# A change to a kernel

A Trainium2 kernel in Tile for eight cores. Each change is traced through the code before it is run; then its result is given, and at the end why.

## The inputs

From the reference program:

~~~python
kernel_name = 'mk_macaron_d2_jaxref_r8_83d8ac'
~~~

The reference program's inputs, by name, type and shape, before any split over the cores:

~~~text
L0_attn_x: bfloat16 [16, 512, 128]
L0_attn_Wq: bfloat16 [128, 128]
L0_attn_bq: bfloat16 [128]
L0_attn_Wk: bfloat16 [128, 128]
L0_attn_bk: bfloat16 [128]
L0_attn_Wv: bfloat16 [128, 128]
L0_attn_bv: bfloat16 [128]
L0_attn_Wo: bfloat16 [128, 128]
L0_attn_bo: bfloat16 [128]
L0_ffn_router_w: bfloat16 [128, 8]
L0_ffn_w1: bfloat16 [8, 128, 256]
L0_ffn_w3: bfloat16 [8, 128, 256]
L0_ffn_w2: bfloat16 [8, 256, 128]
L1_attn_ln_w: bfloat16 [128]
L1_attn_ln_b: bfloat16 [128]
L1_attn_W_qkv: bfloat16 [128, 384]
L1_attn_b_qkv: bfloat16 [384]
L1_attn_W_proj: bfloat16 [128, 128]
L1_attn_b_proj: bfloat16 [128]
L1_ffn_Wg: bfloat16 [128, 8]
L1_ffn_bg: bfloat16 [8]
L1_ffn_W1: bfloat16 [8, 128, 512]
L1_ffn_b1: bfloat16 [8, 512]
L1_ffn_W2: bfloat16 [8, 512, 128]
L1_ffn_b2: bfloat16 [8, 128]
~~~

## The kernel

This version passes the check below. Lines that stand in the diff are not repeated here, as marked.

~~~python
import concourse.bass as bass
import concourse.tile as tile
from concourse import mybir
BF = mybir.dt.bfloat16
HF = mybir.dt.float16
F32 = mybir.dt.float32
AF = mybir.ActivationFunctionType
OP = mybir.AluOpType
AX = mybir.AxisListType
P = 128
NB = 2
NT = 4
T = 512
E = 8
EPS = 1e-5
SCALE = 1.0 / (8.0 ** 0.5)
# ... lines 17 to 25 stand in the diff
        cp = ctx.enter_context(tc.sbuf_pool(name="consts", bufs=1))
# ... lines 27 to 33 stand in the diff
        rw = cp.tile([P, E], BF, name="rw")
        w1 = cp.tile([P, E, 256], BF, name="w1")
        w3 = cp.tile([P, E, 256], BF, name="w3")
        w2 = cp.tile([P, E, 2, P], BF, name="w2")
        def ldx(b):
            SY.dma_start(out=xb[:, b * NT:(b + 1) * NT, :],
                         in_=ins["L0_attn_x"][b].rearrange("(p t) h -> p t h", t=NT))
        ldx(0)
        SY.dma_start(out=rw[:], in_=ins["L0_ffn_router_w"][:, :])
        for (a, z) in ((0, 2), (2, 8)):
            SY.dma_start(out=w1[:, a:z], in_=ins["L0_ffn_w1"][a:z].rearrange("e h f -> h e f"))
            SY.dma_start(out=w3[:, a:z], in_=ins["L0_ffn_w3"][a:z].rearrange("e h f -> h e f"))
            SY.dma_start(out=w2[:, a:z], in_=ins["L0_ffn_w2"][a:z].rearrange("e (f c) h -> f e c h", f=P))
            if a == 0:
                ldx(1)
        wraw = cp.tile([P, 4, P], BF, name="wraw")
        bcols = cp.tile([P, 6], BF, name="bcols")
# ... lines 51 to 83 stand in the diff
        ident = cp.tile([P, P], BF, name="ident")
        G.memset(ident[:], 0.0)
# ... lines 86 to 141 stand in the diff
            ex = sm.tile([P, NT, E], F32, name="ex")
            V.scalar_tensor_tensor(ex[:], th[:], 1.0, den[:], OP.add, OP.mult)
            em = sm.tile([P, NT, E], F32, name="em")
            V.tensor_tensor(em[:], ex[:], msk[:], OP.mult)
            s2 = sm.tile([P, NT], F32, name="s2")
            V.tensor_reduce(s2[:], em[:], AX.X, OP.add)
            if eps:
                s8 = sm.tile([P, NT], F32, name="s8")
                V.tensor_reduce(s8[:], ex[:], AX.X, OP.add)
                V.scalar_tensor_tensor(s2[:], s8[:], eps, s2[:], OP.mult, OP.add)
            r2 = sm.tile([P, NT], F32, name="r2")
            V.reciprocal(r2[:], s2[:])
            comb = sm.tile([P, NT, E], F32, name="comb")
# ... lines 155 to 345 stand in the diff
        wk1 = cp.tile([P, P], HF, name="wk1")
        wv0 = cp.tile([P, P], BF, name="wv0")
        wo0 = cp.tile([P, P], BF, name="wo0")
        wv1 = cp.tile([P, P], HF, name="wv1")
        bc32 = cp.tile([P, 6], F32, name="bc32")
# ... lines 351 to 422 stand in the diff
~~~

## The check

Each version is built for the chip and then run in the instruction-level simulator with its race detector on. The run must end, and the outputs must be finite and agree with the reference within bounds. A version can fail by a data race, a semaphore race, a deadlock, NaN or inf, wrong values, a read of memory that it has not written, or a refusal by the build. The simulator fills memory that was never written with NaN and refuses most reads of bytes that still belong to an earlier tile. Tile gives a tile its slot at its first write; tiles of one tag take their slots in the order in which the code first writes them, while other ready work may be reordered; a deadlock over slots is found when the kernel is built. The race detector takes semaphore waits and drains, with what follows from them, as order. Queue order serves between TensorE's matmuls and transposes, except in the row-tile case below; on another engine it does not order a compute instruction's write after an earlier compute instruction's read, whatever the distance. It also counts as data races, when nothing orders them, two engines on one PSUM bank and 32-partition quadrant, reads included; two matmuls from different row tiles of one tiling mode into one bank and quadrant; and two Pool instructions in which different Q7 cores both read or both write the same 16 partitions, the cores being counted from each operand's start partition. A wait on an engine's compute instruction covers its earlier compute instructions. Most reads of SBUF or PSUM bytes last written under another tensor's name are refused, padding included.

## Change 1, to the kernel above

~~~diff
--- before.py
+++ after.py
@@ -17,9 +17,41 @@
 SHIFT1 = 30.0
 def input_shard_spec():
     return {"L0_attn_x": (("core_a", "core_b", "hbm"), None, None)}
+class Pipeline:
+    def __init__(self):
+        self.now = 0
+        self.items = []
+        self.bg = []
+    def at(self, delay, fn):
+        self.items.append((self.now + delay, delay, len(self.items), fn))
+    def tick(self, steps=1):
+        due = sorted((i for i in self.items if i[0] <= self.now), key=lambda i: i[:3])
+        self.items = [i for i in self.items if i[0] > self.now]
+        for i in due:
+            i[3]()
+        for _ in range(steps):
+            self.step()
+        self.now += 1
+    def step(self):
+        while self.bg:
+            ready, gen = self.bg[0]
+            if not ready():
+                return
+            if next(gen, self) is not self:
+                return
+            self.bg.pop(0)
+    def drain_bg(self):
+        while self.bg:
+            if not self.bg[0][0]():
+                self.tick(0)
+            self.step()
+    def flush(self):
+        while self.items:
+            self.tick(0)
 def kernel(tc, ins, outs):
     nc = tc.nc
     V, S, G, PE, SY = nc.vector, nc.scalar, nc.gpsimd, nc.tensor, nc.sync
+    ET = mybir.EngineType
     from contextlib import ExitStack
     ctx = ExitStack()
     with ctx:
@@ -27,7 +59,7 @@
         wk = ctx.enter_context(tc.sbuf_pool(name="work", bufs=3))
         sm = ctx.enter_context(tc.sbuf_pool(name="small", bufs=4))
         pp = ctx.enter_context(tc.sbuf_pool(name="probs", bufs=4))
-        ps = ctx.enter_context(tc.psum_pool(name="mm", bufs=2))
+        pmm = ctx.enter_context(tc.psum_pool(name="mm", bufs=1))
         py = ctx.enter_context(tc.psum_pool(name="y", bufs=2))
         pm = ctx.enter_context(tc.psum_pool(name="misc", bufs=2))
         xb = cp.tile([P, NB * NT, P], BF, name="xb")
@@ -51,33 +83,24 @@
         wqkv1 = cp.tile([P, 3 * P], BF, name="wqkv1")
         wproj1 = cp.tile([P, P], BF, name="wproj1")
         bob = cp.tile([P, 2, P], BF, name="bob")
-        wg = cp.tile([P, E], BF, name="wg")
-        bgb = cp.tile([P, E], BF, name="bgb")
-        W1 = cp.tile([P, E, 512], BF, name="W1")
-        b1r = cp.tile([E, T], BF, name="b1r")
+        b2 = cp.tile([E, P], BF, name="b2")
+        wgx = cp.tile([P, E], BF, name="wgx")
+        wgb = cp.tile([P, E], BF, name="wgb")
+        W1x = cp.tile([P, E, 512], BF, name="W1x")
+        W1b = cp.tile([P, E, 512], BF, name="W1b")
         W2 = cp.tile([P, E, 4, P], BF, name="W2")
-        def load_late():
-            for a in range(0, E, 4):
-                SY.dma_start(out=W1[:, a:a + 4], in_=ins["L1_ffn_W1"][a:a + 4].rearrange("e h f -> h e f"))
-                SY.dma_start(out=W2[:, a:a + 4], in_=ins["L1_ffn_W2"][a:a + 4].rearrange("e (f c) h -> f e c h", f=P))
-        b2 = cp.tile([E, P], BF, name="b2")
-        def load_mid():
-            for i, n in enumerate(("Wq", "Wk", "Wv", "Wo")):
-                SY.dma_start(out=wraw[:, i, :], in_=ins["L0_attn_" + n][:, :])
-            colsrc = [ins["L0_attn_bq"], ins["L0_attn_bv"],
-                      ins["L1_attn_b_qkv"][0:128], ins["L1_attn_b_qkv"][256:384],
-                      ins["L1_attn_ln_w"], ins["L1_attn_ln_b"]]
-            with nc.allow_non_contiguous_dma(reason="bias columns"):
-                for i, s_ in enumerate(colsrc):
-                    SY.dma_start(out=bcols[:, i:i + 1], in_=s_.rearrange("(p o) -> p o", o=1))
-            SY.dma_start(out=wqkv1[:], in_=ins["L1_attn_W_qkv"][:, :])
-            SY.dma_start(out=wproj1[:], in_=ins["L1_attn_W_proj"][:, :])
-            SY.dma_start(out=bob[:, 0, :], in_=ins["L0_attn_bo"][:].partition_broadcast(P))
-            SY.dma_start(out=bob[:, 1, :], in_=ins["L1_attn_b_proj"][:].partition_broadcast(P))
-            SY.dma_start(out=wg[:], in_=ins["L1_ffn_Wg"][:, :])
-            SY.dma_start(out=bgb[:], in_=ins["L1_ffn_bg"][:].partition_broadcast(P))
-            SY.dma_start(out=b1r[:], in_=ins["L1_ffn_b1"][:, :])
-            SY.dma_start(out=b2[:], in_=ins["L1_ffn_b2"][:, :])
+        for i, n in enumerate(("Wq", "Wk", "Wv", "Wo")):
+            SY.dma_start(out=wraw[:, i, :], in_=ins["L0_attn_" + n][:, :])
+        colsrc = [ins["L0_attn_bq"], ins["L0_attn_bv"],
+                  ins["L1_attn_b_qkv"][0:128], ins["L1_attn_b_qkv"][256:384],
+                  ins["L1_attn_ln_w"], ins["L1_attn_ln_b"]]
+        with nc.allow_non_contiguous_dma(reason="bias columns"):
+            for i, s_ in enumerate(colsrc):
+                SY.dma_start(out=bcols[:, i:i + 1], in_=s_.rearrange("(p o) -> p o", o=1))
+        SY.dma_start(out=bob[:, 0, :], in_=ins["L0_attn_bo"][:].partition_broadcast(P))
+        SY.dma_start(out=bob[:, 1, :], in_=ins["L1_attn_b_proj"][:].partition_broadcast(P))
+        SY.dma_start(out=wqkv1[:], in_=ins["L1_attn_W_qkv"][:, :])
+        SY.dma_start(out=wproj1[:], in_=ins["L1_attn_W_proj"][:, :])
         S.preload_act_table_set("silu_and_others")
         mhalf = cp.tile([P, 8], F32, name="mhalf")
         G.memset(mhalf[:], -0.5)
@@ -86,56 +109,79 @@
         G.affine_select(out=ident[:], in_=ident[:], compare_op=OP.not_equal, fill=1.0, base=0,
                         pattern=[[-1, P]], channel_multiplier=1)
         identh = cp.tile([P, P], HF, name="identh")
+        sel = cp.tile([E, E, P], BF, name="sel")
+        V.memset(sel[:], 0.0)
         V.tensor_copy(identh[:], ident[:])
-        sel = cp.tile([E, E, P], BF, name="sel")
-        G.memset(sel[:], 0.0)
-        G.affine_select(out=sel[:], in_=sel[:], compare_op=OP.not_equal, fill=1.0, base=0,
-                        pattern=[[-1, E], [0, P]], channel_multiplier=1)
         onesz = cp.tile([P, 160], HF, name="onesz")
-        vz = [cp.tile([P, NT * 4, 160], HF, name="vz%d" % i) for i in range(NB)]
+        vzb = [cp.tile([P, NT * 4, 160], HF, name="vzb%d" % i) for i in range(NB)]
+        wgh = cp.tile([P, E], HF, name="wgh")
+        W1 = cp.tile([P, E, 512], HF, name="W1")
+        mmt = [pmm.tile([P, 2, T], F32, name="mm%d" % i) for i in range(2)]
+        cnt = [0]
+        def bank():
+            i = cnt[0]
+            cnt[0] += 1
+            return mmt[i // 2 % 2][:, i % 2, :]
+        def pair():
+            cnt[0] += cnt[0] % 2
+            i = cnt[0]
+            cnt[0] += 2
+            return mmt[i // 2 % 2]
         def mm1(out, lhsT, rhs, start=True, stop=True, **kw):
             PE.matmul(out, lhsT, rhs, start=start, stop=stop, **kw)
-        def stats(src, nm):
+        pl = Pipeline()
+        def stats(src, res):
             st = sm.tile([P, NT, 6], F32, name="st")
             mv = sm.tile([P, NT, 2], F32, name="mv")
+            ve = sm.tile([P, NT], F32, name="ve")
+            rstd = sm.tile([P, NT], F32, name="rstd")
             for t in range(NT):
                 V.bn_stats(st[:, t, :], src[:, t, :])
                 V.bn_aggr(mv[:, t, :], st[:, t, :])
-            ve = sm.tile([P, NT], F32, name="ve")
+                if t == 1:
+                    yield
             V.tensor_scalar(ve[:], mv[:, :, 1], EPS, None, OP.add)
-            rstd = sm.tile([P, NT], F32, name="rstd")
             G.tensor_tensor(rstd[:], ve[:], mhalf[:, 0:NT], OP.pow)
-            return mv, rstd
-        def normT(src, mv, rs, natural=False):
+            yield
+            res += [mv, rstd]
+        def normT(src, mv, rs, res, natural=False, const=False, act=False):
             xn = wk.tile([P, NT, P], HF, name="xn")
             tp = pm.tile([P, NT, P], HF, name="tp", tag="misc")
-            xT = wk.tile([P, T], HF, name="xT")
+            xT = wk.tile([P, T], HF, name="xT", bufs=4)
             for t in range(NT):
                 V.tensor_scalar(xn[:, t, :], src[:, t, :], mv[:, t, 0:1], rs[:, t:t + 1], OP.subtract, OP.mult)
+            if const:
+                V.memset(xn[:, :, P - 1:P], 1.0)
+            yield
+            for t in range(NT):
                 PE.transpose(tp[:, t, :], xn[:, t, :], identh[:])
-            if natural:
-                V.tensor_copy(xT[:].rearrange("h (p t) -> h t p", t=NT), tp[:])
+            yield
+            o, i = (xT[:].rearrange("h (p t) -> h t p", t=NT), tp[:]) if natural else \
+                (xT[:], tp[:].rearrange("p t q -> p (t q)"))
+            if act:
+                S.activation(o, i, AF.Copy)
             else:
-                V.tensor_copy(xT[:], tp[:].rearrange("p t q -> p (t q)"))
-            return xT
-        def route(xT, wr, bias, eps):
+                V.tensor_copy(o, i)
+            yield
+            res.append(xT)
+        def route(xT, wr, eps, res):
             lp = pm.tile([P, NT, E], F32, name="lp", tag="misc")
             for t in range(NT):
                 mm1(lp[:, t, :], xT[:, t * P:(t + 1) * P], wr[:])
+            yield
             l = sm.tile([P, NT, E], F32, name="l")
-            if bias is None:
-                V.tensor_copy(l[:], lp[:])
-            else:
-                V.tensor_tensor(l[:], lp[:], bias[:].unsqueeze(1).to_broadcast([P, NT, E]), OP.add)
+            V.tensor_copy(l[:], lp[:])
             m8 = sm.tile([P, NT, E], F32, name="m8")
             for t in range(NT):
                 V.max(m8[:, t, :], l[:, t, :])
             d = sm.tile([P, NT, E], F32, name="d")
             V.tensor_tensor(d[:], l[:], m8[:, :, 0:1].to_broadcast([P, NT, E]), OP.subtract)
             th = sm.tile([P, NT, E], F32, name="th")
-            S.activation(th[:], d[:], AF.Tanh, scale=0.5)
             msk = sm.tile([P, NT, E], F32, name="msk")
             V.tensor_tensor(msk[:], l[:], m8[:, :, 1:2].to_broadcast([P, NT, E]), OP.is_ge)
+            yield
+            S.activation(th[:], d[:], AF.Tanh, scale=0.5)
+            yield
             den = sm.tile([P, NT, E], F32, name="den")
             V.tensor_scalar(den[:], th[:], -1.0, 1.0, OP.mult, OP.add)
             V.reciprocal(den[:], den[:])
@@ -155,191 +201,228 @@
             V.scalar_tensor_tensor(comb[:], em[:], 0.5, r2[:].unsqueeze(2).to_broadcast([P, NT, E]), OP.mult, OP.mult)
             cb = sm.tile([P, NT, E], HF, name="cb")
             V.tensor_copy(cb[:], comb[:])
+            yield
             ctp = pm.tile([E, NT, P], HF, name="ctp", tag="misc")
             for t in range(NT):
                 PE.transpose(ctp[:, t, :], cb[:, t, :], identh[:])
+            yield
             cT = sm.tile([E, T], HF, name="cT")
             V.tensor_copy(cT[:], ctp[:].rearrange("p t q -> p (t q)"))
-            return comb, cT
-        def ffn0_pre(xin):
-            mv, rs = stats(xin, "f0")
-            xT = normT(xin, mv, rs)
-            comb, cT = route(xT, rw, None, 0.0)
-            return xT, cT
-        def ffn0(xin, xout, pre):
-            xT, cT = pre
+            yield
+            res += [comb, cT]
+        def gate(xT, cT, e, direct):
+            bc = pm.tile([P, T], F32, name="bc", tag="misc")
+            mm1(bc[:], sel[:, e, :], cT[:])
+            xw = wk.tile([P, T], HF, name="xw", bufs=5)
+            if direct:
+                V.tensor_tensor(xw[:], bc[:], xT[:], OP.mult)
+            else:
+                cbc = wk.tile([P, T], HF, name="cbc")
+                S.activation(cbc[:], bc[:], AF.Copy)
+                G.tensor_tensor(xw[:], cbc[:], xT[:], OP.mult)
+            return xw
+        def ffn0_pre(xin, res, act=False):
+            r = []
+            yield from stats(xin, r)
+            yield from normT(xin, r[0], r[1], r, act=act)
+            xT = r[2]
+            yield from route(xT, rw, 0.0, r)
+            res += [xT, r[4], {e: gate(xT, r[4], e, True) for e in range(2)}]
+            yield
+        def ffn0(xin, xout, pre, done):
+            xT, cT, xw = pre
             y = py.tile([P, NT, P], F32, name="y", tag="y")
             for e in range(E):
-                xw = wk.tile([P, T], HF, name="xw")
-                bc = pm.tile([P, T], F32, name="bc", tag="misc")
-                mm1(bc[:], sel[:, e, :], cT[:])
-                if e < 2:
-                    V.tensor_tensor(xw[:], bc[:], xT[:], OP.mult)
-                else:
-                    cbc = wk.tile([P, T], HF, name="cbc")
-                    S.activation(cbc[:], bc[:], AF.Copy)
-                    G.tensor_tensor(xw[:], cbc[:], xT[:], OP.mult)
                 for fc in range(2):
-                    gu = ps.tile([P, 2, T], F32, name="gu", tag="mm")
-                    g, u = gu[:, 0, :], gu[:, 1, :]
+                    g = bank()
                     mm1(g, w1[:, e].rearrange("h (f c) -> h c f", c=2)[:, fc, :], xT[:])
-                    mm1(u, w3[:, e].rearrange("h (f c) -> h c f", c=2)[:, fc, :], xw[:])
-                    sg = wk.tile([P, T], HF, name="sg")
+                    sg = wk.tile([P, T], HF, name="sg", bufs=4)
                     S.activation(sg[:], g, AF.Silu)
-                    h = wk.tile([P, T], HF, name="h")
-                    V.tensor_tensor(h[:], u, sg[:], OP.mult)
-                    for t in range(NT):
-                        mm1(y[:, t, :], h[:, t * P:(t + 1) * P], w2[:, e, fc, :],
-                            start=(e == 0 and fc == 0 and t == 0), stop=(e == E - 1 and fc == 1),
-                            skip_group_check=True)
-            V.tensor_tensor(xout[:], y[:], xin[:], OP.add)
-        def ffn1_pre(x):
-            mv, rs = stats(x, "f1")
-            xT = normT(x, mv, rs)
-            comb, cT = route(xT, wg, bgb, 1e-8)
+                    if fc == 0 and e + 2 < E:
+                        xw[e + 2] = gate(xT, cT, e + 2, False)
+                    def up(e=e, fc=fc, sg=sg):
+                        u = bank()
+                        mm1(u, w3[:, e].rearrange("h (f c) -> h c f", c=2)[:, fc, :], xw[e][:])
+                        h = wk.tile([P, T], HF, name="h", bufs=5)
+                        V.tensor_tensor(h[:], u, sg[:], OP.mult)
+                        def down():
+                            for t in range(NT):
+                                mm1(y[:, t, :], h[:, t * P:(t + 1) * P], w2[:, e, fc, :],
+                                    start=(e == 0 and fc == 0 and t == 0), stop=(e == E - 1 and fc == 1),
+                                    skip_group_check=True)
+                            if e == E - 1 and fc == 1:
+                                V.tensor_tensor(xout[:], y[:], xin[:], OP.add)
+                                done()
+                        pl.at(2, down)
+                    pl.at(1, up)
+                    yield
+        def ffn1_pre(x, res):
+            r = []
+            yield from stats(x, r)
+            yield from normT(x, r[0], r[1], r, const=True)
+            yield from route(r[2], wgh, 1e-8, r)
             yb = pm.tile([P, NT, P], F32, name="yb", tag="misc")
             for t in range(NT):
-                mm1(yb[:, t, :], cT[:, t * P:(t + 1) * P], b2[:])
+                mm1(yb[:, t, :], r[4][:, t * P:(t + 1) * P], b2[:])
+            yield
             V.tensor_tensor(x[:], yb[:], x[:], OP.add)
-            return xT, comb
-        def ffn1(x, pre, out_bf=None):
+            res += [r[2], r[3]]
+        def ffn1(x, pre, done, out_bf=None):
             xT, comb = pre
             for e in range(E):
-                h = wk.tile([P, 4, T], HF, name="h1")
+                ys = []
                 for fh in range(2):
-                    g = ps.tile([P, 2, T], F32, name="g1", tag="mm")
+                    g = pair()
                     for c in range(2):
-                        fc = fh * 2 + c
-                        mm1(g[:, c, :], W1[:, e].rearrange("h (f c) -> h c f", c=4)[:, fc, :], xT[:])
-                        S.activation(h[:, fc, :], g[:, c, :], AF.Gelu_apprx_tanh, bias=b1c[:, e * 4 + fc:e * 4 + fc + 1])
-                y = py.tile([P, NT, P], F32, name="y1", tag="y")
-                for t in range(NT):
-                    for fc in range(4):
-                        mm1(y[:, t, :], h[:, fc, t * P:(t + 1) * P], W2[:, e, fc, :], start=fc == 0, stop=fc == 3)
-                for t in range(NT):
-                    dst = x if (out_bf is None or e < E - 1) else out_bf
-                    V.scalar_tensor_tensor(dst[:, t, :], y[:, t, :], comb[:, t, e:e + 1], x[:, t, :], OP.mult, OP.add)
-        def qkv(zT, wq, wk_, wv, L, b):
+                        mm1(g[:, c, :], W1[:, e].rearrange("h (f c) -> h c f", c=4)[:, fh * 2 + c, :], xT[:])
+                    h = wk.tile([P, 2, T], HF, name="h1", bufs=4)
+                    S.activation(h[:], g[:], AF.Gelu_apprx_tanh)
+                    def down(e=e, fh=fh, h=h, ys=ys):
+                        if fh == 0:
+                            ys.append(py.tile([P, NT, P], F32, name="y1", tag="y"))
+                        y = ys[0]
+                        for t in range(NT):
+                            for c in range(2):
+                                mm1(y[:, t, :], h[:, c, t * P:(t + 1) * P], W2[:, e, fh * 2 + c, :],
+                                    start=fh == 0 and t == 0 and c == 0, stop=fh == 1 and c == 1,
+                                    skip_group_check=True)
+                        if fh == 1:
+                            dst = x if (out_bf is None or e < E - 1) else out_bf
+                            for t in range(NT):
+                                V.scalar_tensor_tensor(dst[:, t, :], y[:, t, :], comb[:, t, e:e + 1], x[:, t, :],
+                                                       OP.mult, OP.add)
+                            if e == E - 1:
+                                done()
+                    pl.at(2, down)
+                    yield
+        def qkv(zT, wq, wk_, wv, L, b, res):
             QT = wk.tile([P, 4, T], HF, name="QT", bufs=2)
             KT = wk.tile([P, T], HF, name="KT", bufs=2)
             qa = wk.tile([P, T], HF, name="qa", bufs=2)
             p = pm.tile([P, T], F32, name="qp", tag="misc")
             mm1(p[:], wq[:], zT[:])
+            yield
             V.tensor_scalar(qa[:], p[:], bt[:, 2 * L:2 * L + 1], None, OP.add)
             p = pm.tile([P, T], F32, name="kp", tag="misc")
             mm1(p[:], wk_[:], zT[:])
-            V.tensor_copy(KT[:], p[:])
             for s in range(4):
                 V.tensor_scalar(QT[:, s, :], qa[:], ms[:, s:s + 1], None, OP.mult)
+            yield
+            V.tensor_copy(KT[:], p[:])
             vp = pm.tile([P, NT, P], F32, name="vp", tag="misc")
             for t in range(NT):
                 mm1(vp[:, t, :], zT[:, t * P:(t + 1) * P], wv)
-            Vz = vz[b]
+            yield
+            Vz = vzb[b]
             V.tensor_copy(Vz[:].rearrange("p t (s w) -> p (t s) w", w=40)[:, :, 0:8],
                           vp[:].rearrange("p t (h d) -> p (t h) d", d=8))
-            return QT, KT, Vz
-        def av(O, Z, Vz, s, kt, rhs, cols, first, last):
+            res += [QT, KT, Vz]
+        def av(acc, lhs, s, kt, rhs, cols, first, last):
             for j in range(4):
-                r = slice(32 * j, 32 * j + 32)
-                mm1(O[r, cols], Vz[:, kt * 4 + j, 32 * s:32 * s + 32], rhs(j), start=first, stop=last,
+                mm1(acc[32 * j:32 * j + 32, cols], lhs(kt * 4 + j, s), rhs(j), start=first, stop=last,
                     skip_group_check=True)
-            for j in range(4):
-                r = slice(32 * j, 32 * j + 32)
-                mm1(Z[r, cols], onesz[:, 32 * s:32 * s + 32], rhs(j), start=first, stop=last,
-                    skip_group_check=True)
-        def proj(O, Z, wo, x, natural=False):
+        def ones_l(kj, s):
+            return onesz[:, 32 * s:32 * s + 32]
+        def proj(O, Z, wo, x, done, natural=False):
             r = wk.tile([P, T], F32, name="r", bufs=2)
             V.reciprocal(r[:], Z[:])
             oT = wk.tile([P, T], HF, name="oT", bufs=2)
             V.tensor_tensor(oT[:], O[:], r[:], OP.mult)
-            y = pm.tile([P, NT, P], F32, name="yo", tag="misc")
-            for t in range(NT):
-                l = oT[:].rearrange("c (p t) -> c t p", t=NT)[:, t, :] if natural else oT[:, t * P:(t + 1) * P]
-                mm1(y[:, t, :], l, wo)
-            V.tensor_tensor(x[:], y[:], x[:], OP.add)
-        def attn0_pre(x, b):
-            mv, rs = stats(x, "a0")
-            zT = normT(x, mv, rs, natural=True)
+            def fin():
+                y = pm.tile([P, NT, P], F32, name="yo", tag="misc")
+                for t in range(NT):
+                    l = oT[:].rearrange("c (p t) -> c t p", t=NT)[:, t, :] if natural else oT[:, t * P:(t + 1) * P]
+                    mm1(y[:, t, :], l, wo)
+                V.tensor_tensor(x[:], y[:], x[:], OP.add)
+                done()
+            pl.at(2, fin)
+        def attn0_pre(x, b, res, act=False):
+            r = []
+            yield from stats(x, r)
+            yield from normT(x, r[0], r[1], r, natural=True, act=act)
             G.tensor_tensor(x[:], x[:], bout[:, 0:1, :].to_broadcast([P, NT, P]), OP.add)
-            return qkv(zT, wq0, wk0, wv0[:], 0, b)
-        def attn0(x, pre):
+            yield from qkv(r[2], wq0, wk0, wv0[:], 0, b, res)
+        def attn0(x, pre, done):
             QT, KT, Vz = pre
             O = py.tile([P, T], F32, name="O", tag="y")
             Z = py.tile([P, T], F32, name="Z", tag="y")
-            todo = []
             for s in range(4):
                 for kp in range(2):
                     Pb = pp.tile([P, 4, 2, 160], BF, name="p0", tag="p0")
-                    w2_ = 160 if kp == 0 else 128
+                    ws = (160, 160 if kp == 0 else 128)
                     for jj in range(2):
-                        g = ps.tile([P, 2, T], F32, name="s0", tag="mm")
-                        for kk, w_ in ((0, 160), (1, w2_)):
+                        g = pair()
+                        for kk in range(2):
                             kt = kp * 2 + kk
                             for c in range(2):
                                 r = slice(64 * jj + 32 * c, 64 * jj + 32 * c + 32)
-                                mm1(g[:, c, kk * 160:kk * 160 + w_], KT[r, kt * P:(kt + 1) * P],
-                                    QT[r, s, kt * P:kt * P + w_])
-                        w_ = 160 + w2_
+                                mm1(g[:, c, kk * 160:kk * 160 + ws[kk]], KT[r, kt * P:(kt + 1) * P],
+                                    QT[r, s, kt * P:kt * P + ws[kk]])
+                        w_ = sum(ws)
                         S.activation(Pb[:, 2 * jj:2 * jj + 2].rearrange("p j k q -> p j (k q)")[:, :, 0:w_],
                                      g[:, :, 0:w_], AF.Exp, scale=SCALE)
-                    if kp == 0:
-                        V.tensor_tensor(Pb[:], Pb[:], mask[:].unsqueeze(1).unsqueeze(1).to_broadcast([P, 4, 2, 160]),
-                                        OP.mult)
-                    else:
-                        for kk, w_ in ((0, 160), (1, 128)):
-                            d = Pb[:, :, kk, 0:w_]
-                            V.tensor_tensor(d, d, mask[:, 0:w_].unsqueeze(1).to_broadcast([P, 4, w_]), OP.mult)
-                    def unit(s=s, kp=kp, Pb=Pb, w2_=w2_):
-                        for kk, w_ in ((0, 160), (1, w2_)):
-                            kt = kp * 2 + kk
-                            av(O, Z, Vz, s, kt, lambda j: Pb[:, j, kk, 0:w_], slice(kt * P, kt * P + w_),
-                               s == 0 and kt == 0, s == 3 and kt == 3)
-                    todo.append(unit)
-                    if len(todo) > 2:
-                        todo.pop(0)()
-            for u in todo:
-                u()
-            proj(O, Z, wo0[:], x, natural=True)
-        def attn1_pre(x, b):
-            mv, rs = stats(x, "a1")
+                        if jj == 1:
+                            if kp == 0:
+                                m4 = mask[:].unsqueeze(1).unsqueeze(1).to_broadcast([P, 4, 2, 160])
+                                V.tensor_tensor(Pb[:], Pb[:], m4, OP.mult)
+                            else:
+                                for kk in range(2):
+                                    d = Pb[:, :, kk, 0:ws[kk]]
+                                    V.tensor_tensor(d, d, mask[:, 0:ws[kk]].unsqueeze(1).to_broadcast([P, 4, ws[kk]]),
+                                                    OP.mult)
+                            def unit(s=s, kp=kp, Pb=Pb, ws=ws):
+                                for acc, lhs in ((O, lambda kj, s: Vz[:, kj, 32 * s:32 * s + 32]), (Z, ones_l)):
+                                    for kk in range(2):
+                                        kt = kp * 2 + kk
+                                        av(acc, lhs, s, kt, lambda j: Pb[:, j, kk, 0:ws[kk]],
+                                           slice(kt * P, kt * P + ws[kk]), s == 0 and kt == 0, s == 3 and kt == 3)
+                                if s == 3 and kp == 1:
+                                    proj(O, Z, wo0[:], x, done, natural=True)
+                            pl.at(3, unit)
+                        yield
+        def attn1_pre(x, b, res):
+            r = []
+            yield from stats(x, r)
+            mv, rs = r
             vz = sm.tile([P, NT], F32, name="vz")
             V.tensor_tensor(vz[:], rs[:], rs[:], OP.mult)
             V.tensor_tensor(vz[:], vz[:], mv[:, :, 1], OP.mult)
             V.tensor_scalar(vz[:], vz[:], EPS, None, OP.add)
             rs2 = sm.tile([P, NT], F32, name="rs2")
             G.tensor_tensor(rs2[:], vz[:], mhalf[:, 0:NT], OP.pow)
+            yield
+            yield
             r12 = sm.tile([P, NT], F32, name="r12")
             V.tensor_tensor(r12[:], rs2[:], rs[:], OP.mult)
-            zT = normT(x, mv, r12)
+            yield from normT(x, mv, r12, r)
             for t in range(NT):
                 z = wk.tile([P, P], F32, name="z")
                 V.tensor_scalar(z[:], x[:, t, :], mv[:, t, 0:1], rs[:, t:t + 1], OP.subtract, OP.mult)
                 G.tensor_tensor(z[:], z[:], bout[:, 1, :], OP.add)
                 G.tensor_tensor(x[:, t, :], x[:, t, :], z[:], OP.add)
-            return qkv(zT, wq1, wk1, wv1[:], 1, b)
-        def attn1(x, pre):
+            yield from qkv(r[2], wq1, wk1, wv1[:], 1, b, res)
+        def attn1(x, pre, done):
             QT, KT, Vz = pre
             O = py.tile([P, T], F32, name="O", tag="y")
             Z = py.tile([P, T], F32, name="Z", tag="y")
-            todo = []
             for s in range(4):
                 for kt in range(NT):
                     Pb = pp.tile([P, 4, T], BF, name="p1", tag="p1")
                     for jj in range(2):
-                        g = ps.tile([P, 2, T], F32, name="s1", tag="mm")
+                        g = pair()
                         for c in range(2):
                             r = slice(64 * jj + 32 * c, 64 * jj + 32 * c + 32)
                             mm1(g[:, c, :], KT[r, kt * P:(kt + 1) * P], QT[r, s, :])
                         S.activation(Pb[:, 2 * jj:2 * jj + 2, :], g[:], AF.Exp, bias=-SHIFT1, scale=SCALE)
-                    def unit(s=s, kt=kt, Pb=Pb):
-                        av(O, Z, Vz, s, kt, lambda j: Pb[:, j, :], slice(0, T),
-                           s == 0 and kt == 0, s == 3 and kt == NT - 1)
-                    todo.append(unit)
-                    if len(todo) > 2:
-                        todo.pop(0)()
-            for u in todo:
-                u()
-            proj(O, Z, wproj1[:], x)
+                        if jj == 1:
+                            def unit(s=s, kt=kt, Pb=Pb):
+                                for acc, lhs in ((O, lambda kj, s: Vz[:, kj, 32 * s:32 * s + 32]), (Z, ones_l)):
+                                    av(acc, lhs, s, kt, lambda j: Pb[:, j, :], slice(0, T),
+                                       s == 0 and kt == 0, s == 3 and kt == NT - 1)
+                                if s == 3 and kt == NT - 1:
+                                    proj(O, Z, wproj1[:], x, done)
+                            pl.at(2, unit)
+                        yield
         wq0 = cp.tile([P, P], BF, name="wq0")
         wk0 = cp.tile([P, P], BF, name="wk0")
         wq1 = cp.tile([P, P], HF, name="wq1")
@@ -351,72 +434,107 @@
         bt = cp.tile([P, 4], F32, name="bt")
         btb = cp.tile([P, 4], BF, name="btb")
         bout = cp.tile([P, 2, P], F32, name="bout")
-        b1c = cp.tile([P, 32], F32, name="b1c")
         ms = cp.tile([P, 4], F32, name="ms")
         mask = cp.tile([P, 160], BF, name="mask")
+        def load_late():
+            SY.dma_start(out=wgx[0:P - 1, :], in_=ins["L1_ffn_Wg"][0:P - 1, :])
+            SY.dma_start(out=wgx[P - 1:P, :], in_=ins["L1_ffn_bg"][:].rearrange("(o e) -> o e", o=1))
+            SY.dma_start(out=wgb[0:P - 1, :], in_=ins["L1_ffn_Wg"][P - 1, :].partition_broadcast(P - 1))
+            SY.dma_start(out=b2[:], in_=ins["L1_ffn_b2"][:, :])
+            SY.dma_start(out=W1x[0:P - 1], in_=ins["L1_ffn_W1"][:, 0:P - 1, :].rearrange("e h f -> h e f"))
+            SY.dma_start(out=W1x[P - 1:P], in_=ins["L1_ffn_b1"][:, :].rearrange("(o e) f -> o e f", o=1))
+            SY.dma_start(out=W1b[0:P - 1], in_=ins["L1_ffn_W1"][:, P - 1, :].partition_broadcast(P - 1))
+            SY.dma_start(out=W2[:], in_=ins["L1_ffn_W2"][:].rearrange("e (f c) h -> f e c h", f=P))
         def prep():
             G.memset(mask[:], 1.0)
             G.affine_select(out=mask[:], in_=mask[:], compare_op=OP.is_ge, fill=0.0, base=0,
                             pattern=[[1, 160]], channel_multiplier=-1)
             G.affine_select(out=mask[:], in_=mask[:], compare_op=OP.is_ge, fill=0.0, base=31,
                             pattern=[[-1, 160]], channel_multiplier=1)
-            G.memset(onesz[:], 0.0)
-            G.memset(onesz[:].rearrange("p (s w) -> p s w", w=40)[:, :, 0:8], 1.0)
-            for t_ in vz:
-                G.memset(t_[:], 0.0)
             V.tensor_reduce(ms[:], ident[:].rearrange("p (j s d) -> p s j d", s=4, d=8), AX.XY, OP.add)
             tpw = pm.tile([P, 4, P], BF, name="tpw", tag="misc")
             for i in range(4):
                 PE.transpose(tpw[:, i, :], wraw[:, i, :], ident[:])
+            yield
             for i, dst in ((0, wq0), (1, wk0), (2, wv0), (3, wo0)):
-                V.tensor_copy(dst[:], tpw[:, i, :])
+                S.activation(dst[:], tpw[:, i, :], AF.Copy)
             V.tensor_copy(bc32[:], bcols[:])
             lb = pm.tile([P, 2], F32, name="lb", tag="misc")
             for i in range(2):
                 mm1(lb[:, i:i + 1], wqkv1[:, 2 * i * P:(2 * i + 1) * P], bcols[:, 5:6])
+            yield
             V.tensor_tensor(bt[:, 2:4], lb[:], bc32[:, 2:4], OP.add)
             V.tensor_copy(bt[:, 0:2], bc32[:, 0:2])
             V.tensor_copy(btb[:], bt[:])
             for i, dst in ((0, wq1), (1, wk1), (2, wv1)):
                 V.tensor_scalar(dst[:], wqkv1[:, i * P:(i + 1) * P], bc32[:, 4:5], None, OP.mult)
+            yield
             po = pm.tile([P, 2, P], F32, name="po", tag="misc")
             mm1(po[:, 0, :], btb[:, 1:2].to_broadcast([P, P]), wo0[:])
             mm1(po[:, 1, :], btb[:, 3:4].to_broadcast([P, P]), wproj1[:])
+            yield
             V.tensor_tensor(bout[:], po[:], bob[:], OP.add)
-            pb1 = pm.tile([P, 4, E], BF, name="pb1", tag="misc")
-            for c in range(4):
-                PE.transpose(pb1[:, c, :], b1r[:].rearrange("e (f c) -> e c f", c=4)[:, c, :], ident[0:E, 0:E])
-            V.tensor_copy(b1c[:].rearrange("p (e c) -> p c e", c=4), pb1[:])
+            G.memset(wgb[96:P, :], 0.0)
+            G.memset(W1b[96:P], 0.0)
+            G.memset(onesz[:], 0.0)
+            G.memset(onesz[:].rearrange("p (s w) -> p s w", w=40)[:, :, 0:8], 1.0)
+            for t_ in vzb:
+                G.memset(t_[:], 0.0)
+            load_late()
+            yield
+        def prep_late():
+            G.tensor_tensor(wgh[:], wgx[:], wgb[:], OP.subtract)
+            yield
+            for e in range(E):
+                G.tensor_tensor(W1[:, e], W1x[:, e], W1b[:, e], OP.subtract)
+                yield
         xs = [cp.tile([P, NT, P], F32, name="xs%d" % b) for b in range(NB)]
         ob = cp.tile([P, NB, NT, P], BF, name="ob")
+        every = [cp.tile([P, 8, NT * P], BF, name="every%d" % b) for b in range(NB)]
         out = outs[0]
-        def last(x, pre, b):
-            ffn1(x, pre, ob[:, b])
-            every = cp.tile([P, 8, NT * P], BF, name="every%d" % b)
-            with tc.collective(replica_groups=[list(range(8))], shared_outs=[every[:]], sems=1) as cc:
+        def send(b):
+            with tc.collective(replica_groups=[list(range(8))], shared_outs=[every[b][:]], sems=1) as cc:
                 (recv,) = cc.sems
-                cc.remote_dma_broadcast_einops(every[:], ob[:, b].rearrange("p t h -> p (t h)"), remote_sem=recv,
+                cc.remote_dma_broadcast_einops(every[b][:], ob[:, b].rearrange("p t h -> p (t h)"), remote_sem=recv,
                                                repeat="R p f -> S p R f")
-                cc.wait_inc(recv, 16, acquire=[every[:]])
+                cc.wait_inc(recv, 16, acquire=[every[b][:]])
             for r in range(0, 8, 2):
                 SY.dma_start(out=out[:].rearrange("(r b) (p t) h -> b p r t h", b=NB, t=NT)[b, :, r:r + 2],
-                             in_=every[:, r:r + 2, :].rearrange("p r (t h) -> p r t h", t=NT))
+                             in_=every[b][:, r:r + 2, :].rearrange("p r (t h) -> p r t h", t=NT))
         xin = [xb[:, b * NT:(b + 1) * NT, :] for b in range(NB)]
         stages = [
-            (lambda b: ffn0_pre(xin[b]), lambda b, p: ffn0(xin[b], xs[b], p)),
-            (lambda b: attn0_pre(xs[b], b), lambda b, p: attn0(xs[b], p)),
-            (lambda b: ffn0_pre(xs[b]), lambda b, p: ffn0(xs[b], xs[b], p)),
-            (lambda b: ffn1_pre(xs[b]), lambda b, p: ffn1(xs[b], p)),
-            (lambda b: attn1_pre(xs[b], b), lambda b, p: attn1(xs[b], p)),
-            (lambda b: ffn1_pre(xs[b]), lambda b, p: last(xs[b], p, b)),
+            (lambda b, r, a: ffn0_pre(xin[b], r, act=a), lambda b, p, d: ffn0(xin[b], xs[b], p, d)),
+            (lambda b, r, a: attn0_pre(xs[b], b, r, act=a), lambda b, p, d: attn0(xs[b], p, d)),
+            (lambda b, r, a: ffn0_pre(xs[b], r, act=a), lambda b, p, d: ffn0(xs[b], xs[b], p, d)),
+            (lambda b, r, a: ffn1_pre(xs[b], r), lambda b, p, d: ffn1(xs[b], p, d)),
+            (lambda b, r, a: attn1_pre(xs[b], b, r), lambda b, p, d: attn1(xs[b], p, d)),
+            (lambda b, r, a: ffn1_pre(xs[b], r), lambda b, p, d: ffn1(xs[b], p, d, ob[:, b])),
         ]
-        pre = [stages[0][0](b) for b in range(NB)]
-        load_mid()
-        for k in range(len(stages)):
-            for b in range(NB):
-                stages[k][1](b, pre[b])
-                if k == 0 and b == 0:
-                    load_late()
-                    prep()
-                if k + 1 < len(stages):
-                    pre[b] = stages[k + 1][0](b)
+        K = len(stages)
+        finished = {(b, -1) for b in range(NB)}
+        def add_bg(b, k, act):
+            pre[b, k] = []
+            pl.bg.append((lambda: (b, k - 1) in finished, stages[k][0](b, pre[b, k], act)))
+        with tc.manual_schedule(engines={ET.PE, ET.Activation, ET.DVE, ET.Pool}):
+            pre = {}
+            G.affine_select(out=sel[:], in_=sel[:], compare_op=OP.not_equal, fill=1.0, base=0,
+                            pattern=[[-1, E], [0, P]], channel_multiplier=1)
+            add_bg(0, 0, False)
+            pl.drain_bg()
+            for k in range(K):
+                for b in range(NB):
+                    nb, nk = (1, k) if b == 0 else (0, k + 1)
+                    if nk < K:
+                        add_bg(nb, nk, k in (0, 2))
+                    if k == 0 and b == 0:
+                        pl.bg.append((lambda: True, prep()))
+                    if k == 1 and b == 0:
+                        pl.bg.append((lambda: True, prep_late()))
+                    def done(b=b, k=k):
+                        finished.add((b, k))
+                        if k == K - 1:
+                            send(b)
+                    for _ in stages[k][1](b, pre[b, k], done):
+                        pl.tick()
+                    pl.drain_bg()
+            pl.flush()
~~~

### Trace

1. The diff, hunk by hunk.
 - A `Pipeline` class: `items` keyed by (due, delay, index) and `bg`, a queue of generators.
 - The PSUM pool `mm` goes to bufs=1 and is later filled by two tiles `mm0`, `mm1`.
 - Loads: `wg`, `bgb`, `b1r` go; `wgx`, `wgb`, `W1x`, `W1b`, `wgh` and an fp16 `W1` come.
 - `sel` is zeroed by VectorE, with its `affine_select` later; `vz` becomes `vzb`; `onesz` and `vzb` are filled in `prep`.
 - `stats`, `normT`, `route`, `qkv`, the `*_pre` functions and the stage bodies become generators; `bank()`/`pair()` hand out PSUM.
 - The FFN-1 biases `L1_ffn_bg` and `L1_ffn_b1` are folded into a constant row; b1c and its transposes go.
 - `every` is allocated up front, `send` runs from `done`, and everything runs inside `manual_schedule` for PE, ACT, DVE and Pool.

2. PSUM space. `mm0` and `mm1` are [P,2,512] fp32, 4 KiB each, so 2 banks each and 4 in all. `y` has 2 and `misc` has 2. The total is 8 of 8, which fits.

3. Does `bank()` or `pair()` give out a bank whose data is still unread in program order? In `ffn0`, step 0 takes bank 0 for g, step 1 takes bank 1 for g, its tick takes bank 2 for u, step 2 takes bank 3. Each g is followed at once by `S.activation(sg[:], g, AF.Silu)`, each u by `V.tensor_tensor(h[:], u, sg[:], OP.mult)`, each pair by its Exp or Gelu. No bank is held across a yield. Every reuse is a tracked write after read of a named tile, and all such edges point backward in program order.

4. Row tiles: in the score matmuls the row tile is 64*jj+32*c and the output is `g[:, c, ...]`, so two row tiles in one pair use two banks. Both kk of one c share the row tile. The next use of the bank waits for the ACT read, which waited for the matmuls. No unordered cross-row-tile write remains.

5. `misc` slots under a fixed order: can two slots lock? `bg` steps only its head, so the background holds at most one tile across a yield (`tp`, `lp`, `ctp`, qp, kp, vp, `tpw`, `lb`, `po`). The foreground's `bc` and `yo` are written and read within one call. `qkv` reads qp before it writes kp, and copies kp before vp. At most two are live, with the reader of the foreground tile always next in order.

6. `y` slots: attention needs both. A stage's last step is at time t. Attn0's last unit is due t+3 and calls `proj`, which reads O and Z there; the following ffn0's first up is due t+2 and its down t+4. ffn0's last down is due t+3; attn0's first unit is scheduled at t+2, due t+5. ffn1's last down is due t+2; attn1's first unit t+4. Attn1's last unit is due t+2; ffn1's first down t+3. For ffn0 to ffn1 both are due t+3 with delay 2. The index decides: the new down is appended with three items present (index 3), while the old one is appended after filtering (index 2), so the old goes first. Even reversed, two `y` tiles would fit two slots.

7. `xw`, 5 slots, is the tight one. Suspicion: do gates of the background `ffn0_pre` exceed five? At foreground step 2e, gate e+2 is written while xw[e-1] still awaits its last up: e-1, e, e+1, e+2, four live. The background's yields are 2 (stats), 3 (normT), 6 (route), so its two gates come on the twelfth call, at tick 11 if it starts at tick 0. Step 11 is e=5, fc=1; the last foreground gate, e=7, came at step 10, and tick 11 has due items run first. Live then: 5, 6, 7 plus two, exactly five. In k=2 the background starts later, since (1,1) must finish. It closes with no slot to spare.

8. Other ring depths. `sg`: two live of 4. `h`: up at i+1, down at i+3, about three of 5. `h1`: three of 4. `p0`: unit u runs at tick 2u+4, and tile u+2 is first written at step 2u+4, three live of 4; `p1` is looser. `QT`, `KT`: foreground plus background, two of 2, and the third comes only a stage later. `xT`: two or three of 4. `cT`, `comb`: about two of 4.

9. Termination of the host loops: `drain_bg` calls `tick(0)` while the head is not ready. The condition `(b, k-1) in finished` is met by items already queued, so time advancing fulfils it. `next(gen, self)` returns self on exhaustion and pops. The results unpack as counted: r = [mv, rstd, xT, comb, cT], so `r[4]` is cT and `r[3]` comb.

10. The bias folding. `xn` has zero mean over features, so feature 127 is minus the sum of the rest; weights W_i - W_127 for i<127 and a constant 1 with row 127 = bias give the same logits and hidden values. `V.memset(xn[:, :, P - 1:P], 1.0)` follows the four writes and precedes the transposes. `wgx`/`W1x` rows 0-126 and 127 are both loaded; `wgb`/`W1b` row 127 comes from the memset. fp16 rounding of the differences is of the size of xn's own rounding.

11. Who orders `G.memset(W1b[96:P], 0.0)` against the Pool subtract, given different Q7 cores? The Trainium skill (GPSIMD Engine Reference) says consecutive Pool instructions are no barrier between cores. The DMA into `W1b[0:P - 1]` overlaps rows 96-126, so it waits for the memset, and `prep_late` waits for the DMA. The memset is issued before `load_late()` in `prep`. The chain closes row 127 as well; `wgb` is alike.

12. Accumulation flags in `ffn1`: start only at fh=0, t=0, c=0. By the Trainium skill's PSUM page, a first_mm clears the bits of the whole bank in the quadrants written; the output has 128 partitions, so t=1..3 overwrite on their first matmul and add afterwards. `y1` is one bank. In attn0, columns 160-287 overwrite and 128-159 add, as cleared bits require; O and Z each own a bank.

13. First reads. `prep` (mask, ms, onesz, vzb, wq0, bout) is drained in k=0, b=0, before `attn0_pre` is queued. `prep_late` is queued in k=1 and drained there, before `ffn1_pre` reads `wgh`. `sel` is selected before the first `gate`. Pool operands are all SBUF: `gate` passes through `cbc`.

14. SBUF: constants about 87 KiB, work about 52, probs 26, small about 10; near 175 KiB of roughly 208, well clear.

15. `send`: `ob[:, b]` is written by the last `scalar_tensor_tensor` before `done()`. Both sends come in the same order on every core. In the last foreground stage Pool has no other work, since `bg` is drained. How the collective behaves inside `manual_schedule` is not printed.

16. Weighing: no fault was found. The riskiest new access is the background `xw` gates in a five-slot ring, closed by the twelfth-call count against `if fc == 0 and e + 2 < E`. The remaining doubt is the collective under the manual order. The forecast is a pass.

Verdict before the run: it passes the check (chance of passing: 80 in 100).

### Result

The version passed the check.

## Why change 1 passed

A near version deadlocked:

~~~text
concourse.bass_interp.DeadlockException: Deadlock detected!
Tile bc_710 (needed by I-711, InstMatmult from kernel.py::131) is waiting for a slot of tag 'misc' of pool 'misc' (bufs=2); all of that tag's slots are held by kp_705, qp_703.
If the tiles on a line above must be live at the same time, raise bufs= for their tag or give some of them another tag.
Core 0, ins I-714, InstActivation from kernel.py::221 deadlocked waiting for instruction I-711, InstMatmult from kernel.py::131 to complete in instruction I-714
Core 0, ins I-715, InstTensorTensor from kernel.py::222 deadlocked waiting for instruction I-714, InstActivation from kernel.py::221 to complete in instruction I-715
[cut]
~~~

From that version to this one:

~~~diff
--- before.py
+++ after.py
@@ -302,12 +302,12 @@
             p = pm.tile([P, T], F32, name="qp", tag="misc")
             mm1(p[:], wq[:], zT[:])
-            p2 = pm.tile([P, T], F32, name="kp", tag="misc")
-            mm1(p2[:], wk_[:], zT[:])
             yield
             V.tensor_scalar(qa[:], p[:], bt[:, 2 * L:2 * L + 1], None, OP.add)
-            V.tensor_copy(KT[:], p2[:])
-            yield
+            p = pm.tile([P, T], F32, name="kp", tag="misc")
+            mm1(p[:], wk_[:], zT[:])
             for s in range(4):
                 V.tensor_scalar(QT[:, s, :], qa[:], ms[:, s:s + 1], None, OP.mult)
+            yield
+            V.tensor_copy(KT[:], p[:])
             vp = pm.tile([P, NT, P], F32, name="vp", tag="misc")
             for t in range(NT):
~~~

The place that decides it is the `misc` tag. Its pool has `bufs=2`, and `manual_schedule` keeps the four engines in the order the code writes. Background generators are paused at `yield` while the foreground runs, and the foreground's `gate` writes a `misc` tile, `bc`. So a paused generator may hold at most one `misc` tile.

In this version `qkv` obeys that. At its first `yield` only qp is held. After it, `V.tensor_scalar(qa[:], p[:], ...)` reads qp before kp's matmul, and at the next `yield` only kp is held. `V.tensor_copy(KT[:], p[:])` then reads kp before vp takes its slot, and vp alone is held at the third.

The near version wrote both `mm1(p[:], wq[:], zT[:])` and `mm1(p2[:], wk_[:], zT[:])` before its first `yield`. The foreground's gate then needed a third slot: the message says `bc_710` waits while `kp_705, qp_703` hold both. Their readers, the `tensor_scalar` and the copy into `KT`, come after that yield, so behind the gate's work. The named I-714 and I-715, an Activation and a TensorTensor, are likely the gate's `cbc` copy and Pool multiply; the latter waits on the former. The rule comes from the message and the stated slot rule.

On a chip. No chip run of this version is shown, and a pass in the simulator leaves that open.

The trace in hindsight. The forecast was right, and step 5 decided it: "the background holds at most one tile across a yield", with "`qkv` reads qp before it writes kp", is exactly what the near version broke. Its list omits only `yb`, also held singly, so the bound stands.

Step 7 is true where it says "at step 2e, gate e+2 is written while xw[e-1] still awaits its last up". The tick after step 2e-1 runs with `now` at 2e-1, so that up, due at 2e, runs after step 2e. Four are live there, and five when the background's two gates come at tick 11, so five slots suffice.

The pass settles the doubt in steps 15 and 16 about the collective inside `manual_schedule`, for the simulator only. Step 14's sum was rounded and unneeded.

To carry over. When a Tile kernel is turned into interleaved generators under a fixed engine order, count for each pool tag the tiles held across every yield, plus those the other code writes before their readers run, against bufs.
